# A change to a kernel

A Trainium2 kernel in raw Bass. Each change is traced through the code before it is run; then its result is given, and at the end why.

## The inputs

From the reference program:

~~~python
kernel_name = 'mk_seq_postln_d1_jaxref_r8_ddb7d6'
~~~

The reference program's inputs, by name, type and shape:

~~~text
L0_attn_x: float32 [2, 1024, 128]
L0_attn_norm_m_w: float32 [128]
L0_attn_in_proj_w: float32 [512, 128]
L0_attn_conv_w: float32 [256, 1, 4]
L0_attn_conv_b: float32 [256]
L0_attn_x_proj_w: float32 [33, 256]
L0_attn_dt_w: float32 [256, 1]
L0_attn_dt_b: float32 [256]
L0_attn_A_log: float32 [256, 16]
L0_attn_D_skip: float32 [256]
L0_attn_out_proj_w: float32 [128, 256]
L0_attn_norm_attn_w: float32 [128]
L0_attn_q_w: float32 [128, 128]
L0_attn_k_w: float32 [64, 128]
L0_attn_v_w: float32 [64, 128]
L0_attn_o_w: float32 [128, 128]
L0_attn_norm_ffn_w: float32 [128]
L0_attn_gate_w: float32 [341, 128]
L0_attn_up_w: float32 [341, 128]
L0_attn_down_w: float32 [128, 341]
L0_ffn_w1: float32 [128, 512]
L0_ffn_b1: float32 [512]
L0_ffn_w2: float32 [512, 128]
L0_ffn_b2: float32 [128]
~~~

## The kernel

This version passes the check below. Parts that the changes do not touch are left out, as marked.

~~~python
import concourse.bass as bass
from concourse import mybir
from contextlib import ExitStack
BATCH, SEQ, D = 2, 1024, 128
DI, NSTATE, DCONV = 256, 16, 4
HEADS, KV, HD = 4, 2, 32
FFN, MLP = 341, 512
CT = 512
NC = SEQ // CT
NH = DI // 128
NS, DS = 4, 32
NG, DG = NSTATE // NS, DI // DS
QT = SEQ // 128
# ... lines 14 to 20 stand in the diff
          "less1": 1, "less2": 1}
def offsets(cols):
    at, out = 0, {}
    for name, n in cols.items():
        out[name] = (at, n)
        at += n
    return out, at
W_AT, W_ALL = offsets(W_COLS)
C_AT, C_ALL = offsets(C_COLS)
# ... lines 30 to 36 stand in the diff
    "brep_ready": 4, "crep_ready": 4, "brep_stored": 4, "crep0_stored": 2, "crep1_stored": 2,
    "drep_ready": 8, "durep_ready": 8, "decay_ready": 64, "drive_ready": 32, "state_ready": 64,
    "hc_ready": 32, "hc_summed": 64, "yskip_ready": 4, "y_ready": 4,
    "outproj_ready": 2, "h1_ready": 2, "xn2_ready": 2, "qk_ready": 2, "v_ready": 1, "v_stored": 1,
    "part1_ready": 2, "rest1_ready": 2, "part2_ready": 2, "part3_ready": 2,
    "stack_ready": 12, "stack_a_stored": 9, "stack_b_stored": 3,
    "scores_ready": 34,
    "max_ready": 32, "maxpart_ready": 4, "maxrow_a_stored": 2,
    "maxrow_b_stored": 2, "scorest_ready": 48, "probs_ready": 48, "pv_ready": 12, "probsum_ready": 8, "den_ready": 1, "logden_ready": 2,
    "rden_ready": 2, "attn_stored": 2,
    "oproj_ready": 2, "h2_ready": 2, "xn3_ready": 2,
# ... lines 48 to 52 left out
def build(nc, x, wts, cst, convw, b2, out):
# ... lines 54 to 57 left out
    with ctx:
        def sb(name, shape, dt=fp32):
            return ctx.enter_context(nc.sbuf_tensor(name, shape, dt))
        def sem(name):
            return ctx.enter_context(nc.semaphore(name))
        w_sb = sb("w_sb", [128, W_ALL])
        c_sb = sb("c_sb", [128, C_ALL])
        def W(name, a=0, b=None):
            at, n = W_AT[name]
            return w_sb[:, at + a:at + (n if b is None else b)]
        def C(name):
            at, n = C_AT[name]
# ... lines 70 to 76 stand in the diff
        wq_sb = sb("wq_sb", [128, D])
        wk_sb = sb("wk_sb", [128, HEADS, HD])
        wv_sb = sb("wv_sb", [128, KV * HD])
        wgate_sb = sb("wgate_sb", [128, FFN])
        wup_sb = sb("wup_sb", [128, FFN])
        wdown_sb = sb("wdown_sb", [128, 3, D])
        a_sb = sb("a_sb", [128, DG * NG])
        nega_sb = sb("nega_sb", [128, DG * NG])
        cbh_sb = sb("cbh_sb", [128, NH])
        dskh_sb = sb("dskh_sb", [128, NH])
        identb = sb("identb", [128, 128], bf16)
# ... lines 88 to 91 left out
        xn_sb = sb("xn_sb", [128, DCONV - 1 + SEQ])
        xs_sb = sb("xs_sb", [128, NC, NH, CT])
# ... lines 94 to 109 left out
        convw_sb = decay_sb[:, 0:2, :].rearrange("p a t -> p (a t)").rearrange("p (j d) -> p j d", j=DCONV)
        v_sb, th_sb = drive_sb, state_sb[:, 0:4, :]
# ... lines 112 to 137 left out
        s_sb = delta_sb[:, 0, :, :]
        ln1_sb = delta_sb[:, 1, :, :]
        gelu_sb = crep_sb
        stats_sb = sb("stats_sb", [128, QT, 6])
        mv_sb = sb("mv_sb", [128, QT, 2])
        lv_sb = sb("lv_sb", [128, QT])
        spare_sb = sb("spare_sb", [128, 1])
        rs2_sb = sb("rs2_sb", [128, QT])
        ps = ctx.enter_context(nc.psum_tensor("ps", [128, 8 * CT], fp32))
        def bank(k, a=0, b=CT, rows=slice(0, 128)):
            return ps[rows, k * CT + a:k * CT + b]
# ... lines 149 to 155 stand in the diff
        ROW_BANK = [4, 0]
        MEANSQ = [4, 5, 4, 2, 7, 7, 6, 7, 0, 1]
        loaded = sem("loaded")
        rest_loaded = sem("rest_loaded")
        consts_loaded = sem("consts_loaded")
        x_loaded = sem("x_loaded")
        out_free = sem("out_free")
        setup_dve = sem("setup_dve")
        setup_pool = sem("setup_pool")
        S = {name: sem(name) for name in SIGNALS}
        def twice(tile):
            return tile.rearrange("p (w t) -> p w t", w=1).to_broadcast([128, 2, CT])
        def turns(b):
            return lambda name, k: b * SIGNALS[name] + k
        def stack_target(u):
            c, m, pair = stack_unit(u)
            at = slice(c * CT, (c + 1) * CT)
            return kstack[0:96, m, :, at] if pair == 0 else qstack[0:96, m, 2 * pair - 2:2 * pair, at]
# ... lines 174 to 176 left out
        def _(sp):
# ... lines 178 to 180 left out
            sp.dma_start(convw_sb[:, :, :].rearrange("p j d -> p (j d)"),
                         convw.to_broadcast([128, DCONV * DI])).then_inc(loaded, 16)
# ... lines 183 to 192 left out
        def _(pool):
            nc.gpsimd.memset(xn_sb[:, 0:DCONV - 1], 0.0)
# ... lines 195 to 197 left out
            nc.gpsimd.tensor_scalar(wbc_sb[:, :, :, :],
                                    W("xp").rearrange("p (h n) -> p h n", h=NH)[:, :, 0:32]
                                    .rearrange("p h (a n) -> p h a n", a=1).to_broadcast([128, NH, 3, 32]),
                                    0.5, 1.0, ALU.mult, ALU.mult)
            for h in range(NH):
                nc.gpsimd.tensor_scalar(wdt_sb[:, h, :], W("xp", 33 * h + 32, 33 * h + 33).to_broadcast([128, 128]),
                                        0.5, 1.0, ALU.mult, ALU.mult)
            nc.gpsimd.tensor_scalar(dskh_sb[:, :], W("dsk"), 0.5, 1.0, ALU.mult, ALU.mult)
            pool.wait_ge(consts_loaded, 16)
            for n, scale in ((0, 0.5), (1, 1.0)):
                last = nc.gpsimd.tensor_scalar(selbc_sb[:, 16 * n:16 * n + 16, :],
                                               C("sum")[:, 16 * n:16 * n + 16].rearrange("p (n a) -> p n a", a=1)
                                               .to_broadcast([128, 16, 32]), scale, 1.0, ALU.mult, ALU.mult)
            last.then_inc(setup_pool, 1)
            pool.wait_ge(rest_loaded, 16)
            pool.wait_ge(consts_loaded, 16)
            nc.gpsimd.tensor_scalar(wout_sb[:, :, :].rearrange("p h n -> p (h n)"), W("out"), 0.5, 1.0, ALU.mult,
                                    ALU.mult)
            nc.gpsimd.tensor_scalar(wq_sb[:, :], W("q"), W("na"), float(HD) ** -0.5, ALU.mult, ALU.mult)
            nc.gpsimd.tensor_scalar(wk_sb[:, :, :].rearrange("p (k r) d -> p k r d", k=KV),
                                    W("k").rearrange("p (k a d) -> p k a d", k=KV, a=1)
                                    .to_broadcast([128, KV, HEADS // KV, HD]), W("na"), 1.0, ALU.mult, ALU.mult)
            nc.gpsimd.tensor_scalar(wv_sb[:, :], W("v"), W("na"), 1.0, ALU.mult, ALU.mult)
            nc.gpsimd.tensor_scalar(wgate_sb[:, :], W("gate"), W("nf"), 1.0, ALU.mult, ALU.mult)
            nc.gpsimd.tensor_scalar(wup_sb[:, :], W("up"), W("nf"), 1.0, ALU.mult, ALU.mult)
            nc.gpsimd.tensor_scalar(wdown_sb[:, :, :].rearrange("p h n -> p (h n)"), W("down"), 0.5, 1.0, ALU.mult,
                                    ALU.mult)
            nc.gpsimd.tensor_copy(identb[:, :], C("ident"))
            nc.gpsimd.tensor_copy(maskb[:, :], C("mask")).then_inc(setup_pool, 1)
            with pool.Fori(0, BATCH) as b:
                count = turns(b)
                pool.wait_ge(S["delta_ready"], count("delta_ready", 2))
                nc.gpsimd.tensor_tensor(du_sb[:, 1, :, :], delta_sb[:, 1, :, :], xs_sb[:, 1, :, :],
                                        ALU.mult).then_inc(S["du1_ready"], 1)
                for k in range(32):
# ... lines 233 to 241 left out
                    nc.gpsimd.tensor_tensor(hc_sb[:, slot:slot + 2, :], state_sb[:, st:st + 2, :],
                                            twice(crep_sb[:, c, ng, :]), ALU.mult).then_inc(S["hc_ready"], 1)
                for c in range(NC):
                    at = slice(c * CT, (c + 1) * CT)
                    pool.wait_ge(S["part2_ready"], count("part2_ready", c + 1))
                    nc.gpsimd.tensor_tensor(part_sb[2][:, :, at], rest_sb[:, c, :, :], part_sb[1][:, :, at],
                                            ALU.subtract).then_inc(S["part3_ready"], 1)
                for c in range(NC):
                    pool.wait_ge(S["ln1_ready"], count("ln1_ready", c + 1))
                    nc.gpsimd.tensor_tensor(s_sb[:, c, :], ln1_sb[:, c, :], b2_sb[:, :].to_broadcast([128, CT]),
                                            ALU.add).then_inc(S["ln1bias_ready"], 1)
        @block.scalar
        def _(act):
# ... lines 255 to 257 left out
            def rstd(count, k, eps):
                act.wait_ge(S["meansq_ready"], count("meansq_ready", k + 1))
                nc.scalar.activation(log_sb[:, k % 2, :], bank(MEANSQ[k]), ACT.Ln,
                                     bias=eps_sb[:, eps:eps + 1]).then_inc(S["log_ready"], 1)
                act.wait_ge(S["log_ready"], count("log_ready", k + 1))
                nc.scalar.activation(rstd_sb[:, k % 2, :], log_sb[:, k % 2, :], ACT.Exp,
                                     scale=-0.5).then_inc(S["rstd_ready"], 1)
            def first_squares(x_loads, k):
                act.wait_ge(x_loaded, x_loads)
                for c in range(NC):
                    squares(x_sb[:, c * CT:(c + 1) * CT], k + c)
            act.preload_act_table_set(LN_EXP)
            first_squares(16, 0)
            for c in range(NC):
                rstd(turns(0), c, 0)
            with act.Fori(0, BATCH) as b:
                count = turns(b)
                act.wait_ge(loaded, 32)
# ... lines 276 to 287 stand in the diff
                                         scale=0.5).then_inc(S["tanh_ready"], 1)
                def bc_part1(c):
                    act.wait_ge(S["bcraw_ready"], count("bcraw_ready", c + 1))
                    nc.scalar.activation(bc1_sb[0:96, c, :], bank(XPROJ_BANK[c], rows=slice(0, 96)),
                                         ACT.Copy).then_inc(S["bc1_ready"], 1)
                def bc_part2(c):
                    act.wait_ge(S["bcrest_ready"], count("bcrest_ready", c + 1))
                    nc.scalar.activation(bc2_sb[0:96, c, :], bcrest_sb[0:96, c, :],
                                         ACT.Copy).then_inc(S["bc2_ready"], 1)
                def abs_exp(c, between):
# ... lines 298 to 301 left out
                    nc.scalar.activation(e_sb[:, c, :, :], l_sb[:, c, :, :], ACT.Exp,
                                         scale=-1.0).then_inc(S["expabs_ready"], 1)
                def log1p(c):
                    act.wait_ge(S["expabs_ready"], count("expabs_ready", c + 1))
                    nc.scalar.activation(l_sb[:, c, :, :], e_sb[:, c, :, :], ACT.Ln,
                                         bias=C("ones")[:, 0:1]).then_inc(S["log1p_ready"], 1)
                def store_b(k):
                    c, g = k // 2, 2 * (k % 2)
                    act.wait_ge(S["brep_ready"], count("brep_ready", k + 1))
                    nc.scalar.activation(brep_sb[:, c, g:g + 2, :], banks(B_BANK[k], 2),
                                         ACT.Copy).then_inc(S["brep_stored"], 1)
                def store_c1(k):
# ... lines 314 to 326 stand in the diff
                store_b(1)
                abs_exp(1, bc_part1)
                bc_part2(1)
                log1p(1)
                act.preload_act_table_set("exp_and_others")
                act.wait_ge(out_free, 16 * b + 16)
                act.wait_ge(S["nega_ready"], count("nega_ready", 1))
                for i in range(64):
                    pr, c, ng, s = scan_tile(i)
                    if ng == 0:
# ... lines 337 to 340 left out
                    nc.scalar.activation(decay_sb[:, i % NDEC, :], bank(s), ACT.Exp,
                                         scale=nega_sb[:, col:col + 1]).then_inc(S["decay_ready"], 1)
                    if i == 1:
                        store_b(2)
                        tanh_z(5)
# ... lines 346 to 350 left out
                    if i == 9:
                        tanh_z(6)
                    if i == 16:
                        tanh_z(7)
# ... lines 355 to 395 left out
                def inverse_sum(c):
# ... lines 397 to 402 left out
                    nc.scalar.activation(rden_sb[:, c, :], log_sb[:, c, :], ACT.Exp,
                                         scale=-1.0).then_inc(S["rden_ready"], 1)
# ... lines 405 to 417 left out
                        rstd(count, 4, 0)
                inverse_sum(1)
                def gate_tanh(u):
                    rows = slice(0, FM[u % 3])
                    act.wait_ge(S["gateup_ready"], count("gateup_ready", u + 1))
                    if u >= 4:
                        act.wait_ge(S["gsilu_ready"], count("gsilu_ready", u - 3))
                    nc.scalar.activation(th_sb[rows, u % 4, :], bank(2 * (u % 3), rows=rows), ACT.Tanh,
                                         scale=0.5).then_inc(S["gtanh_ready"], 1)
                act.preload_act_table_set("exp_and_others")
# ... lines 428 to 438 stand in the diff
                    act.wait_ge(S["centered_ready"], count("centered_ready", c + 1))
                    squares(bank(c), 6 + c)
                for c in range(NC):
                    rstd(count, 6 + c, 1)
                for u in range(8):
                    m = u % MM
                    if u == 4:
                        first_squares(16 * b + 32, 8)
                    act.wait_ge(S["mlp_ready"], count("mlp_ready", u + 1))
                    nc.scalar.activation(gelu_sb[:, u // MM, m, :], bank(2 + u % 4), ACT.Gelu,
                                         bias=W("b1", m, m + 1)).then_inc(S["gelu_ready"], 1)
# ... lines 450 to 453 left out
                nc.scalar.activation(lv_sb[:, :], mv_sb[:, :, 1], ACT.Ln,
                                     bias=eps_sb[:, 1:2]).then_inc(S["logvar_ready"], 1)
                act.wait_ge(S["logvar_ready"], count("logvar_ready", 1))
                nc.scalar.activation(rs2_sb[:, :], lv_sb[:, :], ACT.Exp,
                                     scale=-0.5).then_inc(S["rstd2_ready"], 1)
        @block.vector
        def _(dve):
            nc.vector.memset(kstack[96:98, 0, :, :], 1.0)
            dve.wait_ge(loaded, 32)
            nc.vector.tensor_scalar(win_sb[:, :], W("in"), W("nm"), None, ALU.mult).then_inc(setup_dve, 1)
# ... lines 464 to 470 stand in the diff
                dve.wait_ge(x_loaded, x_loads)
                for c in range(NC):
                    dve.wait_ge(S["rstd_ready"], count("rstd_ready", k + c + 1))
                    nc.vector.tensor_tensor(xn_sb[:, DCONV - 1 + c * CT:DCONV - 1 + (c + 1) * CT],
                                            x_sb[:, c * CT:(c + 1) * CT], rstd_sb[:, c, :],
                                            ALU.mult).then_inc(S["xn_ready"], 1)
            first_norm(turns(0), 16, 0)
# ... lines 478 to 490 stand in the diff
                def dt(c):
                    dve.wait_ge(S["dtraw_ready"], count("dtraw_ready", c + 1))
                    for h in range(NH):
                        nc.vector.tensor_scalar(dt_sb[:, c, h, :], bank(XPROJ_BANK[c] + 1), W("dtw", h, h + 1),
                                                W("dtb", h, h + 1), ALU.mult, ALU.add).then_inc(S["dtpre_ready"], 1)
                def bc_rest(c):
                    dve.wait_ge(S["bc1_ready"], count("bc1_ready", c + 1))
                    nc.vector.scalar_tensor_tensor(out=bcrest_sb[0:96, c, :], in0=bc1_sb[0:96, c, :],
                                                   scalar=C("less1")[0:96, :],
                                                   in1=bank(XPROJ_BANK[c], rows=slice(0, 96)), op0=ALU.mult,
                                                   op1=ALU.add).then_inc(S["bcrest_ready"], 1)
                def bc_parts(c):
                    dve.wait_ge(S["bc2_ready"], count("bc2_ready", c + 1))
                    nc.vector.scalar_tensor_tensor(out=bc_sb[0:96, c, :], in0=bc2_sb[0:96, c, :],
                                                   scalar=C("less2")[0:96, :], in1=bcrest_sb[0:96, c, :],
                                                   op0=ALU.mult, op1=ALU.add).then_inc(S["bcparts_ready"], 1)
# ... lines 507 to 510 left out
                def round_u(c):
                    dve.wait_ge(S["expabs_ready"], count("expabs_ready", c + 1))
                    nc.vector.tensor_scalar(u_sb[:, c, :, :], e_sb[:, c, :, :], 1.0, None,
                                            ALU.add).then_inc(S["u_ready"], 1)
                def residue(c):
                    dve.wait_ge(S["u_ready"], count("u_ready", c + 1))
                    nc.vector.scalar_tensor_tensor(out=u_sb[:, c, :, :], in0=u_sb[:, c, :, :], scalar=-1.0,
                                                   in1=e_sb[:, c, :, :], op0=ALU.add,
                                                   op1=ALU.subtract).then_inc(S["resid_ready"], 1)
                def relu_log(c):
                    dve.wait_ge(S["log1p_ready"], count("log1p_ready", c + 1))
                    nc.vector.scalar_tensor_tensor(out=delta_sb[:, c, :, :], in0=dt_sb[:, c, :, :], scalar=0.0,
                                                   in1=l_sb[:, c, :, :], op0=ALU.max,
                                                   op1=ALU.add).then_inc(S["relulog_ready"], 1)
                def delta(c):
                    dve.wait_ge(S["relulog_ready"], count("relulog_ready", c + 1))
                    nc.vector.tensor_tensor(delta_sb[:, c, :, :], delta_sb[:, c, :, :], u_sb[:, c, :, :],
# ... lines 528 to 542 stand in the diff
                dve.wait_ge(S["delta_ready"], count("delta_ready", 1))
                nc.vector.tensor_tensor(du_sb[:, 0, :, :], delta_sb[:, 0, :, :], xs_sb[:, 0, :, :],
                                        ALU.mult).then_inc(S["du0_ready"], 1)
                store_c0(0)
                bc_rest(1)
                store_c0(1)
                round_u(1)
                bc_parts(1)
                residue(1)
                def drive(k):
                    _, c, ng, _ = scan_tile(2 * k)
# ... lines 554 to 560 left out
                    nc.vector.tensor_tensor(drive_sb[:, slot:slot + 2, :], banks(DU_BANK[k // 4 % 2], 2),
                                            twice(brep_sb[:, c, ng, :]), ALU.mult).then_inc(S["drive_ready"], 1)
                def finish_y(k):
                    h, c = k // NC, k % NC
                    dve.wait_ge(S["hc_summed"], count("hc_summed", 32 * h + 8 * c + 24))
                    nc.vector.scalar_tensor_tensor(out=y_sb[:, c, h, :], in0=xs_sb[:, c, h, :],
                                                   scalar=dskh_sb[:, h:h + 1], in1=bank(4 + c), op0=ALU.mult,
                                                   op1=ALU.add).then_inc(S["yskip_ready"], 1)
                    dve.wait_ge(S["yskip_ready"], count("yskip_ready", k + 1))
                    nc.vector.tensor_tensor(y_sb[:, c, h, :], y_sb[:, c, h, :], zs_sb[:, c, h, :],
                                            ALU.mult).then_inc(S["y_ready"], 1)
                def add_mamba(c):
                    dve.wait_ge(S["outproj_ready"], count("outproj_ready", c + 1))
                    nc.vector.tensor_tensor(h1_sb[:, c * CT:(c + 1) * CT], x_sb[:, c * CT:(c + 1) * CT], bank(2 + c),
                                            ALU.add).then_inc(S["h1_ready"], 1)
                drive(0)
                for i in range(64):
# ... lines 578 to 589 left out
                    nc.vector.tensor_tensor_scan(state_sb[:, i % NST, :], decay_sb[:, i % NDEC, :],
                                                 drive_sb[:, i % NDRV, :], first,
                                                 ALU.mult, ALU.add).then_inc(S["state_ready"], 1)
# ... lines 593 to 602 left out
                def attention_norm(c):
                    dve.wait_ge(S["rstd_ready"], count("rstd_ready", 2 + c + 1))
                    nc.vector.tensor_tensor(xn2_sb[:, c * CT:(c + 1) * CT], h1_sb[:, c * CT:(c + 1) * CT],
                                            rstd_sb[:, c, :], ALU.mult).then_inc(S["xn2_ready"], 1)
# ... lines 607 to 633 left out
                def weighted_values(c):
                    dve.wait_ge(S["rden_ready"], count("rden_ready", c + 1))
                    nc.vector.tensor_tensor(attn_sb[:, c * CT:(c + 1) * CT], rden_sb[:, c, :], bank(6),
                                            ALU.mult).then_inc(S["attn_stored"], 1)
                for n in range(QT * HEADS):
                    K = (n // HEADS + 1) * 128
                    dve.wait_ge(S["scores_ready"], count("scores_ready", n + n // 18 + 1))
                    nc.vector.tensor_reduce(negmax_sb[:, n:n + 1], ps[:, scores_bank(n) * CT:scores_bank(n) * CT + K], AX.X,
# ... lines 642 to 655 left out
                def add_attention(c):
                    dve.wait_ge(S["oproj_ready"], count("oproj_ready", c + 1))
                    nc.vector.tensor_tensor(h2_sb[:, c * CT:(c + 1) * CT], h1_sb[:, c * CT:(c + 1) * CT],
                                            bank(OPROJ_BANK[c]), ALU.add).then_inc(S["h2_ready"], 1)
                def swiglu_norm(c):
                    dve.wait_ge(S["rstd_ready"], count("rstd_ready", 4 + c + 1))
                    nc.vector.tensor_tensor(xn2_sb[:, c * CT:(c + 1) * CT], h2_sb[:, c * CT:(c + 1) * CT],
                                            rstd_sb[:, c, :], ALU.mult).then_inc(S["xn3_ready"], 1)
                def swiglu(u):
# ... lines 665 to 667 left out
                    nc.vector.scalar_tensor_tensor(out=v_sb[rows, u % 4, :], in0=th_sb[rows, u % 4, :], scalar=1.0,
                                                   in1=bank(2 * (u % 3), rows=rows), op0=ALU.add,
                                                   op1=ALU.mult).then_inc(S["gsilu_ready"], 1)
                    dve.wait_ge(S["gsilu_ready"], count("gsilu_ready", u + 1))
                    nc.vector.tensor_tensor(swi_sb[rows, c, m, :], v_sb[rows, u % 4, :],
                                            bank(2 * (u % 3) + 1, rows=rows), ALU.mult).then_inc(S["swiglu_ready"], 1)
                def add_residuals(c):
                    dve.wait_ge(S["down_ready"], count("down_ready", c + 1))
                    nc.vector.tensor_tensor(s_sb[:, c, :], h2_sb[:, c * CT:(c + 1) * CT], bank(6 + c),
                                            ALU.add).then_inc(S["h3_ready"], 1)
                    dve.wait_ge(S["h3_ready"], count("h3_ready", c + 1))
                    nc.vector.tensor_tensor(s_sb[:, c, :], s_sb[:, c, :], x_sb[:, c * CT:(c + 1) * CT],
                                            ALU.add).then_inc(S["sum_ready"], 1)
                weighted_values(0)
                for g in range(4, 12):
                    _, _, _, q0 = st_unit(4 * g)
                    probs = pt_sb[:, g % 2, :, q0:CT]
                    dve.wait_ge(S["probs_ready"], count("probs_ready", 4 * g + 4))
                    if g == 4:
                        nc.vector.tensor_copy(probsum_sb[:, :, :], probs).then_inc(S["probsum_ready"], 1)
                    else:
                        dve.wait_ge(S["probsum_ready"], count("probsum_ready", g - 4))
                        nc.vector.tensor_tensor(probsum_sb[:, :, q0:CT], probsum_sb[:, :, q0:CT], probs,
                                                ALU.add).then_inc(S["probsum_ready"], 1)
                    if g == 5:
                        add_attention(0)
                    if g == 9:
                        swiglu_norm(0)
# ... lines 696 to 702 stand in the diff
                    swiglu(u)
                add_residuals(1)
                for c in range(NC):
                    dve.wait_ge(S["rstd_ready"], count("rstd_ready", 6 + c + 1))
                    nc.vector.tensor_tensor(ln1_sb[:, c, :], rstd_sb[:, c, :], bank(c),
                                            ALU.mult).then_inc(S["ln1_ready"], 1)
                for t in range(QT):
                    dve.wait_ge(S["mlpout_ready"], count("mlpout_ready", t // 4 + 1))
                    nc.vector.bn_stats(stats_sb[:, t, :], bank(6 + t // 4, (t % 4) * 128, (t % 4) * 128 + 128)
                                       ).then_inc(S["stats_ready"], 1)
                dve.wait_ge(S["stats_ready"], count("stats_ready", QT))
# ... lines 714 to 720 left out
                for t in range(QT):
                    last = nc.vector.tensor_scalar(out_sb[:, t, :],
                                                   bank(6 + t // 4, (t % 4) * 128, (t % 4) * 128 + 128),
                                                   mv_sb[:, t, 0:1], rs2_sb[:, t:t + 1], ALU.subtract, ALU.mult)
                last.then_inc(S["out_ready"], 1)
        @block.tensor
        def _(pe):
            mm = nc.tensor.matmul
            def meansq(count, k):
                pe.wait_ge(S["square_ready"], count("square_ready", k + 1))
                mm(bank(MEANSQ[k]), C("mean"), sq_sb[:, k % 2, :], start=True,
                   stop=True).then_inc(S["meansq_ready"], 1)
            pe.wait_ge(consts_loaded, 16)
            for c in range(NC):
                meansq(turns(0), c)
            with pe.Fori(0, BATCH) as b:
                count = turns(b)
# ... lines 738 to 756 stand in the diff
                    pe.wait_ge(S["gated_ready"], count("gated_ready", 2 * c + 2))
                    for h in range(NH):
                        last = mm(bank(XPROJ_BANK[c] + 1), wdt_sb[:, h, :], xs_sb[:, c, h, :], start=(h == 0),
                                  stop=(h == NH - 1))
                    last.then_inc(S["dtraw_ready"], 1)
                def x_proj_bc(c):
                    for h in range(NH):
                        last = mm(bank(XPROJ_BANK[c], rows=slice(0, 96)),
                                  wbc_sb[:, h, :, :].rearrange("p a n -> p (a n)"), xs_sb[:, c, h, :],
                                  start=(h == 0), stop=(h == NH - 1))
                    last.then_inc(S["bcraw_ready"], 1)
                def spread_b(k):
                    c = k // 2
                    if k == 0:
                        pe.wait_ge(S["gated_ready"], count("gated_ready", 5))
# ... lines 772 to 775 left out
                    for w in range(2):
                        n = 4 * (2 * (k % 2) + w)
                        last = mm(bank(B_BANK[k] + w), selbc_sb[0:96, n:n + 4, :].rearrange("p n r -> p (n r)"),
                                  bc_sb[0:96, c, :], start=True, stop=True)
                    last.then_inc(S["brep_ready"], 1)
                def spread_c(k):
                    c = k // 2
                    if k == 0:
                        pe.wait_ge(S["dtpre_ready"], count("dtpre_ready", 2))
                    if k == 1:
                        pe.wait_ge(S["crep0_stored"], count("crep0_stored", 1))
                    if k >= 2:
                        pe.wait_ge(S["brep_stored"], count("brep_stored", k + 1))
                    for w in range(2):
                        n = 16 + 4 * (2 * (k % 2) + w)
# ... lines 791 to 802 stand in the diff
                spread_b(1)
                spread_c(0)
                x_proj_bc(1)
                def spread(q, k, src, ready):
                    pr, c, _, _ = scan_tile(8 * q)
                    for s in range(2):
                        h, j = (2 * pr + s) // 4, (2 * pr + s) % 4
                        last = mm(bank(k + s), C("selD")[:, 128 * j:128 * j + 128], src[:, c, h, :], start=True,
                                  stop=True)
                    last.then_inc(S[ready], 1)
                def out_proj(c):
# ... lines 814 to 817 left out
                    for h in range(NH):
                        last = mm(bank(2 + c), wout_sb[:, h, :], y_sb[:, c, h, :], start=(h == 0), stop=(h == NH - 1))
                    last.then_inc(S["outproj_ready"], 1)
                def qk(c):
# ... lines 822 to 825 left out
                    mm(bank(2 * c), wq_sb[:, :], xn2, start=True, stop=True)
                    mm(bank(2 * c + 1), wk_sb[:, :, :].rearrange("p a n -> p (a n)"), xn2, start=True,
                       stop=True).then_inc(S["qk_ready"], 1)
                def values():
                    pe.wait_ge(S["stack_a_stored"], count("stack_a_stored", 8))
                    for t in range(QT):
                        last = mm(bank(4, 64 * t, 64 * t + 64), xn2_sb[:, t * 128:(t + 1) * 128], wv_sb[:, :],
                                  start=True, stop=True)
                    last.then_inc(S["v_ready"], 1)
# ... lines 835 to 842 left out
                in_proj(5)
# ... lines 844 to 849 left out
                for i in range(64):
# ... lines 851 to 857 left out
                    if i == 4:
                        in_proj(6)
                    if i == 6:
                        in_proj(7)
# ... lines 862 to 871 left out
                    if i == 8:
                        pe.wait_ge(S["gated_ready"], count("gated_ready", 8))
# ... lines 874 to 876 left out
                    mm(bank(4 + c, rows=slice(32 * j, 32 * j + 32)), C("sum"), hc_sb[:, i % NHC, :],
# ... lines 878 to 880 left out
                def scores(n):
# ... lines 882 to 897 left out
                    for k0 in range(0, K, CT):
                        k1 = min(k0 + CT, K)
                        mm(bank(scores_bank(n) + k0 // CT, 0, k1 - k0), qstack[0:96, 0, h, i * 128:(i + 1) * 128],
                           kstack[0:96, 0, h // 2, k0:k1], start=True, stop=(k1 < K))
                    mm(bank(scores_bank(n) + k0 // CT, k1 - k0 - 128, k1 - k0), identb[:, :], maskb[:, :],
                       start=False, stop=True).then_inc(S["scores_ready"], 1)
                def max_rows(c):
# ... lines 905 to 908 left out
                    for h in range(HEADS):
                        for i in range(4):
                            last = mm(bank(ROW_BANK[c] + h, i * 128, (i + 1) * 128, rows=slice(96, 98)),
                                      maxpart_sb[:, c, i * HEADS + h, :], identb[:, :], start=True, stop=True)
                    last.then_inc(S["scores_ready"], 1)
                def scores_t(v):
# ... lines 915 to 928 left out
                    at = slice(c * CT + q0, (c + 1) * CT)
                    mm(o, kstack[0:98, 0, h // 2, j * 128:(j + 1) * 128], qstack[0:98, 0, h, at], start=True,
                       stop=False)
                    last = mm(o, kstack[0:96, 1, h // 2, j * 128:(j + 1) * 128], qstack[0:96, 1, h, at], start=False,
                              stop=(j < 4 * c))
                    if j >= 4 * c:
                        last = mm(bank(st_bank(v), q0, q0 + 128), maskb[:, :], identb[:, :], start=False, stop=True)
                    last.then_inc(S["scorest_ready"], 1)
                def weighted(g):
# ... lines 938 to 941 left out
                    for k in (6, 7) if c == 0 else (6,):
                        for h in range(HEADS):
                            kv = h // (HEADS // KV)
                            last = mm(bank(k, q0, CT, rows=slice(32 * h, 32 * h + 32)),
                                      vt_sb[:, j, kv * HD:(kv + 1) * HD] if k == 6 else C("ones")[:, 0:32],
                                      pt_sb[:, g % 2, h, q0:CT], start=(j == 0), stop=(j == 4 * c + 3))
                    last.then_inc(S["pv_ready"], 1)
                def stack(u):
# ... lines 950 to 954 left out
                    for e in range(2):
                        row = 64 * e if pair == 0 else 64 * (pair - 1) + 32 * e
                        rows = slice(row, row + 32)
                        for g, n in enumerate(parts[m]):
                            last = mm(bank(4 + 2 * (u % 2) + e, rows=slice(32 * g, 32 * g + 32)), identb[:, rows],
                                      part_sb[n][:, which, c * CT:(c + 1) * CT], start=True, stop=True)
                    last.then_inc(S["stack_ready"], 1)
                def o_proj(c):
                    pe.wait_ge(S["attn_stored"], count("attn_stored", c + 1))
                    mm(bank(OPROJ_BANK[c]), W("o"), attn_sb[:, c * CT:(c + 1) * CT], start=True,
                       stop=True).then_inc(S["oproj_ready"], 1)
                def gate_up(u):
# ... lines 967 to 972 left out
                    mm(bank(2 * (u % 3), rows=rows), wgate_sb[:, m * 128:m * 128 + FM[m]], xn3, start=True, stop=True)
                    mm(bank(2 * (u % 3) + 1, rows=rows), wup_sb[:, m * 128:m * 128 + FM[m]], xn3, start=True,
                       stop=True).then_inc(S["gateup_ready"], 1)
                def down(c):
                    for m in range(3):
                        pe.wait_ge(S["swiglu_ready"], count("swiglu_ready", 3 * c + m + 1))
                        last = mm(bank(6 + c), wdown_sb[0:FM[m], m, :], swi_sb[0:FM[m], c, m, :], start=(m == 0),
                                  stop=(m == 2))
                    last.then_inc(S["down_ready"], 1)
                def center(c):
                    pe.wait_ge(S["sum_ready"], count("sum_ready", c + 1))
                    mm(bank(c), C("center"), s_sb[:, c, :], start=True,
# ... lines 985 to 1016 left out
                for h in range(HEADS):
                    last = mm(bank(7, rows=slice(32 * h, 32 * h + 32)), C("ones")[:, 0:32], probsum_sb[:, h, :],
                              start=True, stop=True)
                last.then_inc(S["den_ready"], 1)
# ... lines 1021 to 1034 left out
                for u in range(8):
# ... lines 1036 to 1039 left out
                    mm(bank(2 + u % 4), W("w1", m * 128, (m + 1) * 128), ln1_sb[:, c, :], start=True,
# ... lines 1041 to 1043 left out
                for c in range(NC):
                    pe.wait_ge(S["gelu_ready"], count("gelu_ready", MM * (c + 1)))
                    pe.wait_ge(S["ln1bias_ready"], count("ln1bias_ready", c + 1))
                    for t in range(4):
                        o = bank(6 + c, t * 128, (t + 1) * 128)
                        for m in range(MM):
                            mm(o, gelu_sb[:, c, m, t * 128:(t + 1) * 128], W("w2", m * 128, (m + 1) * 128),
                               start=(m == 0), stop=False)
                        last = mm(o, s_sb[:, c, t * 128:(t + 1) * 128], C("ident"), start=False, stop=True)
                    last.then_inc(S["mlpout_ready"], 1)
# ... lines 1054 to 1070 left out
def kernel(**inputs):
    import numpy as np
    import concourse.bacc as bacc
    from concourse.bass_utils import run_bass_kernel_spmd
    f = {k.replace("L0_", ""): np.asarray(v) for k, v in inputs.items()}
    def halves(a, n):
        return a.reshape(n, 128, -1).transpose(1, 0, 2).reshape(128, -1)
    down = np.zeros((384, D), np.float32)
    down[:FFN] = f["attn_down_w"].T
    alog = f["attn_A_log"].reshape(DG, DS, NG, NS).transpose(3, 1, 0, 2).reshape(128, DG * NG)
    parts = {
        "in": f["attn_in_proj_w"].T, "xp": halves(f["attn_x_proj_w"].T, 2), "out": halves(f["attn_out_proj_w"].T, 2),
        "q": f["attn_q_w"].T, "k": f["attn_k_w"].T, "v": f["attn_v_w"].T, "o": f["attn_o_w"].T,
# ... lines 1084 to 1090 stand in the diff
    wts = np.ascontiguousarray(np.concatenate([parts[k] for k in W_COLS], axis=1))
    p, q = np.arange(128)[:, None], np.arange(128)[None, :]
    eye = (p == q).astype(np.float32)
    consts = {
        "ident": eye, "center": eye - np.float32(1 / 128), "mean": np.full((128, 128), 1 / 128, np.float32),
        "selD": np.concatenate([(p % 32 == q % 32) & (p // 32 == j) for j in range(4)], axis=1),
        "sum": (p % 32 == np.arange(32)[None, :]).astype(np.float32),
        "mask": np.where(q > p, np.float32(-1e30), np.float32(0)),
        "ones": np.ones((128, 128), np.float32),
        "less1": -(p // 32 >= 1).astype(np.float32), "less2": -(p // 32 >= 2).astype(np.float32),
    }
    cst = np.ascontiguousarray(np.concatenate([consts[k] for k in C_COLS], axis=1).astype(np.float32))
    arrays = {
        "x": np.ascontiguousarray(f["attn_x"].reshape(BATCH * SEQ, D).T), "wts": wts, "cst": cst,
        "convw": np.ascontiguousarray(f["attn_conv_w"][:, 0, :].T.reshape(1, -1)), "b2": f["ffn_b2"].reshape(D, 1),
# ... lines 1106 to 1111 left out
    return np.ascontiguousarray(r.results[0]["out"].transpose(1, 0, 2)).reshape(BATCH, SEQ, D)
~~~

## The check

Each version is built for the chip and then run in the instruction-level simulator with its race detector on. The run must end, and the outputs must be finite and agree with the reference within bounds. A version can fail by a data race, a semaphore race, a deadlock, NaN or inf, wrong values, a read of memory that it has not written, or a refusal by the build. The simulator fills memory that was never written with NaN and refuses most reads of bytes that still belong to an earlier tile.

## Change 1, to the kernel above

~~~diff
--- before.py
+++ after.py
@@ -14,7 +14,7 @@
 FM = [128, 128, FFN - 256]
 MM = MLP // 128
 EPS_RMS, EPS_LN = 1e-6, 1e-5
-W_COLS = {"in": 512, "xp": 2 * 33, "nm": 1, "na": 1, "nf": 1, "cb": 2, "dtw": 2, "dtb": 2, "dsk": 2,
+W_COLS = {"in": 512, "xp": 2 * 33, "nm": 1, "na": 1, "nf": 1, "cb": 2, "taps": DCONV, "dtw": 2, "dtb": 2, "dsk": 2,
           "b1": 4, "alog": 32, "out": 256, "q": 128, "k": 64, "v": 64, "o": 128, "gate": FFN,
           "up": FFN, "down": 384, "w1": 512, "w2": 512}
 C_COLS = {"ident": 128, "center": 128, "mean": 128, "selD": 4 * 128, "sum": 32, "mask": 128, "ones": 128,
@@ -30,7 +30,7 @@
 W_FIRST = W_AT["out"][0]
 SIGNALS = {
     "a_ready": 1, "nega_ready": 1, "square_ready": 8, "meansq_ready": 8, "log_ready": 8, "rstd_ready": 8, "xn_ready": 2,
-    "inproj_ready": 8, "tanh_ready": 8, "gated_ready": 8,
+    "inproj_ready": 8, "tap_ready": 2 * DCONV, "tanh_ready": 8, "gated_ready": 8,
     "dtraw_ready": 2, "bcraw_ready": 2, "bc1_ready": 2, "bcrest_ready": 2, "bc2_ready": 2, "bcparts_ready": 2,
     "dtpre_ready": 4, "abs_ready": 2, "expabs_ready": 2, "log1p_ready": 2,
     "u_ready": 2, "resid_ready": 2, "relulog_ready": 2, "delta_ready": 2, "du0_ready": 1, "du1_ready": 1,
@@ -70,7 +70,7 @@
             return c_sb[:, at:at + n]
         b2_sb = sb("b2_sb", [D, 1])
         win_sb = sb("win_sb", [128, 2 * DI])
-        wconv_sb = sb("wconv_sb", [128, DCONV, DI])
+        wconv_sb = sb("wconv_sb", [128, DCONV, 128])
         wbc_sb = sb("wbc_sb", [128, NH, 3, 32])
         wdt_sb = sb("wdt_sb", [128, NH, 128])
         wout_sb = sb("wout_sb", [128, NH, D])
@@ -149,7 +149,9 @@
         DU_BANK = [2, 6]
         XPROJ_BANK = [4, 6]
         B_BANK, C_BANK = [2, 0, 6, 6], [4, 4, 6, 6]
-        IN_BANK = [0, 1, 2, 3, 2, 5, 5, 5]
+        IN_BANK = [0, 1, 3, 2, 0, 5, 5, 5]
+        TANH_AT = [0, 1, 2, 4]
+        X_ORDER = [1, 0, 3, 2]
         def banks(k, n, rows=slice(0, 128)):
             return ps[rows, k * CT:(k + n) * CT].rearrange("p (w t) -> p w t", w=n)
         OPROJ_BANK = [7, 6]
@@ -276,12 +278,17 @@
                 nc.scalar.activation(a_sb[:, :], W("alog"), ACT.Exp).then_inc(S["a_ready"], 1)
                 act.preload_act_table_set("exp_and_others")
                 act.wait_ge(setup_dve, N_SETUP_DVE)
-                def tanh_x(u):
-                    act.wait_ge(S["inproj_ready"], count("inproj_ready", u + 1))
-                    half = u % 2
-                    nc.scalar.activation(v_sb[:, u, :], bank(IN_BANK[u]), ACT.Identity, bias=W("cb", half, half + 1))
-                    nc.scalar.activation(th_sb[:, u, :], bank(IN_BANK[u]), ACT.Tanh, scale=0.5,
-                                         bias=cbh_sb[:, half:half + 1]).then_inc(S["tanh_ready"], 1)
+                def tanh_x(n):
+                    u = X_ORDER[n]
+                    if u % 2:
+                        act.wait_ge(S["tap_ready"], count("tap_ready", DCONV * (u // 2 + 1)))
+                        nc.scalar.activation(th_sb[:, u, :], v_sb[:, u, :], ACT.Tanh,
+                                             scale=0.5).then_inc(S["tanh_ready"], 1)
+                    else:
+                        act.wait_ge(S["inproj_ready"], count("inproj_ready", n + 1))
+                        nc.scalar.activation(v_sb[:, u, :], bank(IN_BANK[u]), ACT.Identity, bias=W("cb", 0, 1))
+                        nc.scalar.activation(th_sb[:, u, :], bank(IN_BANK[u]), ACT.Tanh, scale=0.5,
+                                             bias=cbh_sb[:, 0:1]).then_inc(S["tanh_ready"], 1)
                 def tanh_z(u):
                     act.wait_ge(S["inproj_ready"], count("inproj_ready", u + 1))
                     nc.scalar.activation(zs_sb[:, u // 2 - 2, u % 2, :], bank(IN_BANK[u]), ACT.Tanh,
@@ -314,13 +321,14 @@
                     act.wait_ge(S["crep_ready"], count("crep_ready", k + 1))
                     nc.scalar.activation(crep_sb[:, 1, 2 * (k % 2):2 * (k % 2) + 2, :], banks(C_BANK[k], 2),
                                          ACT.Copy).then_inc(S["crep1_stored"], 1)
-                for u in range(3):
-                    tanh_x(u)
+                for n in range(2):
+                    tanh_x(n)
                 act.wait_ge(consts_loaded, 16)
                 abs_exp(0, bc_part1)
                 bc_part2(0)
+                tanh_x(2)
+                tanh_z(4)
                 tanh_x(3)
-                tanh_z(4)
                 act.preload_act_table_set(LN_EXP)
                 log1p(0)
                 store_b(0)
@@ -428,11 +436,10 @@
                 gate_tanh(0)
                 swiglu_squares(1)
                 gate_tanh(1)
-                gate_tanh(2)
                 act.preload_act_table_set(LN_EXP)
                 rstd(count, 5, 0)
                 act.preload_act_table_set("exp_and_others")
-                for u in range(3, 6):
+                for u in range(2, 6):
                     gate_tanh(u)
                 act.preload_act_table_set(LN_EXP)
                 for c in range(NC):
@@ -464,7 +471,7 @@
             nc.vector.tensor_scalar(cbh_sb[:, :], W("cb"), 0.5, None, ALU.mult).then_inc(setup_dve, 1)
             dve.wait_ge(setup_dve, 2)
             for j in range(DCONV):
-                last = nc.vector.tensor_tensor(wconv_sb[:, j, :], win_sb[:, 0:DI], convw_sb[:, j, :], ALU.mult)
+                last = nc.vector.tensor_tensor(wconv_sb[:, j, :], win_sb[:, 0:128], convw_sb[:, j, 0:128], ALU.mult)
             last.then_inc(setup_dve, 1)
             assert N_SETUP_DVE == 3
             def first_norm(count, x_loads, k):
@@ -478,13 +485,29 @@
             with dve.Fori(0, BATCH) as b:
                 count = turns(b)
                 dve.wait_ge(setup_pool, 2)
-                def gate_x(u):
-                    dve.wait_ge(S["tanh_ready"], count("tanh_ready", u + 1))
+                def convolve(c, taps):
+                    for j in taps:
+                        back = DCONV - 1 - j
+                        lo = back if c == 0 else 0
+                        v = v_sb[:, 2 * c + 1, lo:CT]
+                        at = IN_BANK[2 * c + 1] * CT
+                        raw = ps[:, at + lo - back:at + CT - back]
+                        if back == 0:
+                            dve.wait_ge(S["inproj_ready"], count("inproj_ready", 2 * c + 1))
+                            nc.vector.tensor_scalar(v, raw, W("taps", j, j + 1), W("cb", 1, 2), ALU.mult,
+                                                    ALU.add).then_inc(S["tap_ready"], 1)
+                        else:
+                            dve.wait_ge(S["tap_ready"], count("tap_ready", DCONV * c + back))
+                            nc.vector.scalar_tensor_tensor(out=v, in0=raw, scalar=W("taps", j, j + 1), in1=v,
+                                                           op0=ALU.mult, op1=ALU.add).then_inc(S["tap_ready"], 1)
+                def gate_x(n):
+                    u = X_ORDER[n]
+                    dve.wait_ge(S["tanh_ready"], count("tanh_ready", TANH_AT[n] + 1))
                     nc.vector.scalar_tensor_tensor(out=xs_sb[:, u // 2, u % 2, :], in0=th_sb[:, u, :], scalar=1.0,
                                                    in1=v_sb[:, u, :], op0=ALU.add,
                                                    op1=ALU.mult).then_inc(S["gated_ready"], 1)
                 def gate_z(u):
-                    dve.wait_ge(S["tanh_ready"], count("tanh_ready", u + 1))
+                    dve.wait_ge(S["tanh_ready"], count("tanh_ready", 4 if u == 4 else u + 1))
                     zs = zs_sb[:, u // 2 - 2, u % 2, :]
                     nc.vector.scalar_tensor_tensor(out=zs, in0=zs, scalar=1.0, in1=bank(IN_BANK[u]), op0=ALU.add,
                                                    op1=ALU.mult).then_inc(S["gated_ready"], 1)
@@ -528,15 +551,19 @@
                                             ALU.subtract).then_inc(S["delta_ready"], 1)
                 dve.wait_ge(S["a_ready"], count("a_ready", 1))
                 nc.vector.tensor_scalar(nega_sb[:, :], a_sb[:, :], -1.0, None, ALU.mult).then_inc(S["nega_ready"], 1)
-                for u in range(3):
-                    gate_x(u)
+                convolve(0, (3, 2, 1, 0))
+                gate_x(0)
+                gate_x(1)
+                convolve(1, (3, 2))
                 dt(0)
+                convolve(1, (1, 0))
                 bc_rest(0)
                 round_u(0)
-                gate_x(3)
                 residue(0)
+                gate_x(2)
                 bc_parts(0)
                 gate_z(4)
+                gate_x(3)
                 relu_log(0)
                 dt(1)
                 delta(0)
@@ -696,7 +723,7 @@
                 weighted_values(1)
                 add_attention(1)
                 for u in range(6):
-                    if u == 3:
+                    if u == 2:
                         swiglu_norm(1)
                     if u == 4:
                         add_residuals(0)
@@ -738,19 +765,20 @@
                 pe.wait_ge(setup_dve, N_SETUP_DVE)
                 def in_proj(u):
                     c, half = u // 2 % 2, u % 2
-                    pe.wait_ge(S["xn_ready"], count("xn_ready", 2 if u else 1))
+                    pe.wait_ge(S["xn_ready"], count("xn_ready", 1 if u == 1 else 2))
                     if u == 4:
-                        pe.wait_ge(S["tanh_ready"], count("tanh_ready", 3))
+                        pe.wait_ge(S["tanh_ready"], count("tanh_ready", 2))
                     if u == 5:
                         pe.wait_ge(S["crep0_stored"], count("crep0_stored", 2))
                     if u > 5:
                         pe.wait_ge(S["gated_ready"], count("gated_ready", u))
-                    if u < 4:
+                    if u in (0, 2):
                         for j in range(DCONV):
-                            last = mm(bank(IN_BANK[u]), wconv_sb[:, j, half * 128:(half + 1) * 128],
-                                      xn_sb[:, c * CT + j:c * CT + j + CT], start=(j == 0), stop=(j == DCONV - 1))
+                            last = mm(bank(IN_BANK[u]), wconv_sb[:, j, :], xn_sb[:, c * CT + j:c * CT + j + CT],
+                                      start=(j == 0), stop=(j == DCONV - 1))
                     else:
-                        last = mm(bank(IN_BANK[u]), win_sb[:, DI + half * 128:DI + (half + 1) * 128],
+                        at = 128 if u < 4 else DI + half * 128
+                        last = mm(bank(IN_BANK[u]), win_sb[:, at:at + 128],
                                   xn_sb[:, DCONV - 1 + c * CT:DCONV - 1 + (c + 1) * CT], start=True, stop=True)
                     last.then_inc(S["inproj_ready"], 1)
                 def x_proj_dt(c):
@@ -791,12 +819,12 @@
                         last = mm(bank(C_BANK[k] + w), selbc_sb[0:96, n:n + 4, :].rearrange("p n r -> p (n r)"),
                                   bc_sb[0:96, c, :], start=True, stop=True)
                     last.then_inc(S["crep_ready"], 1)
-                for u in range(3):
-                    in_proj(u)
+                for n in range(3):
+                    in_proj(X_ORDER[n])
                 pe.wait_ge(setup_pool, 2)
                 x_proj_dt(0)
                 x_proj_bc(0)
-                in_proj(3)
+                in_proj(X_ORDER[3])
                 in_proj(4)
                 x_proj_dt(1)
                 spread_b(0)
@@ -1084,7 +1112,7 @@
         "gate": f["attn_gate_w"].T, "up": f["attn_up_w"].T, "down": halves(down, 3),
         "w1": f["ffn_w1"], "w2": halves(f["ffn_w2"], 4),
         "nm": f["attn_norm_m_w"][:, None], "na": f["attn_norm_attn_w"][:, None], "nf": f["attn_norm_ffn_w"][:, None],
-        "cb": f["attn_conv_b"].reshape(2, 128).T, "dtw": f["attn_dt_w"].reshape(2, 128).T,
+        "cb": f["attn_conv_b"].reshape(2, 128).T, "taps": f["attn_conv_w"][128:, 0, :], "dtw": f["attn_dt_w"].reshape(2, 128).T,
         "dtb": f["attn_dt_b"].reshape(2, 128).T, "dsk": f["attn_D_skip"].reshape(2, 128).T,
         "b1": f["ffn_b1"].reshape(4, 128).T, "alog": alog,
     }
~~~

### Trace

1. The hunks, in order.
   - `W_COLS` gains `"taps": DCONV`, four columns ahead of `"out"`.
   - `SIGNALS` gains `tap_ready`, 8 per turn.
   - `wconv_sb` shrinks to `[128, DCONV, 128]`.
   - `IN_BANK` becomes `[0, 1, 3, 2, 0, 5, 5, 5]`; `TANH_AT` and `X_ORDER` are new.
   - ACT: `tanh_x(n)` is indexed by position. Odd u reads `v_sb`; even u reads its bank. The calls become n = 0, 1, then 2, `tanh_z(4)`, n = 3.
   - ACT: `gate_tanh(2)` moves after `rstd(count, 5, 0)`.
   - DVE: the `wconv_sb` setup covers only half 0. `convolve`, a new `gate_x`, a new wait in `gate_z`, and a new call order are added.
   - DVE: `swiglu_norm(1)` moves to `u == 2`.
   - PE: `in_proj` has new waits, an unconvolved odd half, and issue order 1, 0, 3, 2, 4.
   - Host: `parts` gains `taps`.

2. Taps data. The host gives `f["attn_conv_w"][128:, 0, :]`, shape [128, 4], which matches four columns of `W_COLS`. `W("taps", j, j + 1)` gives a [128, 1] scalar. The `W_COLS` entry lies before `"out"`, so `W_FIRST` shifts along with it. DVE already waits on `loaded` at 32 before it uses `W("in")`, which lies in the same leading part. The new bytes therefore have a writer under this name.

3. `wconv_sb`. The setup writes `wconv_sb[:, j, :]` from `win_sb[:, 0:128]` and `convw_sb[:, j, 0:128]`, 128 columns each. The only printed readers are `in_proj(0)` and `in_proj(2)`, with `wconv_sb[:, j, :]`. The shapes agree. The odd halves use `win_sb[:, 128:256]`, because `at = 128 if u < 4`.

4. `inproj_ready`. PE issues u = 1, 0, 3, 2, 4, so the counts are 1, 2, 3, 4, 5.
   - `convolve(0)` waits for `2 * 0 + 1 = 1`, which is u = 1; `convolve(1)` waits for 3, which is u = 3.
   - `tanh_x(1)` (u = 0) waits for 2, and `tanh_x(3)` (u = 2) waits for 4.
   - `tanh_z(4)` waits for 5. Each count names the right producer.

5. Does `convolve` read the right columns? For c = 0, j = 0: `back` = 3, `lo` = 3, `v` is columns 3 to 511, and `raw` starts at bank 1 column 0 and ends at column 508. For c = 1, j = 0: `lo` = 0 and `at` = 2 * 512 = 1024, so `raw` spans 1021 to 1532. Its first three columns are the last three of bank 1, which hold u = 1, chunk 0. That is the intended history, and bank 1 is next written by `spread_b(1)`, after `spread_b(0)`, whose wait is at `gated_ready` 5. The `back == 0` tap initialises all 512 columns and adds the bias. Each later tap waits `tap_ready` at 4c + back, so 1, 2, 3 for c = 0 and 5, 6, 7 for c = 1. The same-engine read-after-write is therefore guarded by a semaphore. Each instruction takes one tensor input from PSUM and the other from SBUF, which the Trainium skill's PSUM page permits (at most one PSUM tensor input per VectorE instruction).

6. `tanh_ready`. ACT increments run: n = 0 (u = 1) gives 1, n = 1 (u = 0) gives 2, n = 2 (u = 3) gives 3, `tanh_z(4)` gives 4, n = 3 (u = 2) gives 5. `TANH_AT = [0, 1, 2, 4]` makes `gate_x` wait for 1, 2, 3, 5, and `gate_z(4)` waits for 4. All match. Odd u waits `tap_ready` 4 or 8, that is, the whole convolution.

7. Bank reuse by `in_proj(4)`. It writes bank 0 after `tanh_ready` 2. The second increment is the Tanh of u = 0, the last reader of bank 0; the Identity stands ahead of it on the ScalarE queue, which the Trainium skill's PSUM page calls strict FIFO. This closes the bank.

8. Could the new order hang? `gate_z(4)` needs `tanh_z(4)`, which needs `in_proj(4)`. PE reaches `in_proj(4)` after `x_proj_dt(0)` (which waits on `gated_ready` 2), `x_proj_bc(0)` and `in_proj(2)`. DVE gives those two gates right after `convolve(0)`. ACT's `abs_exp(0, bc_part1)` needs `dt(0)`, which DVE issues between the halves of `convolve(1)`; the printed lines close no loop here.

9. `gated_ready`. DVE's order is now `gate_x(0)`, `gate_x(1)`, `gate_x(2)`, `gate_z(4)`, `gate_x(3)`. The increments are:
   - 1: u = 1, writing `xs_sb[:, 0, 1, :]`
   - 2: u = 0, writing `xs_sb[:, 0, 0, :]`
   - 3: u = 3, writing `xs_sb[:, 1, 1, :]`
   - 4: `gate_z(4)`, writing `zs_sb[:, 0, 0, :]`
   - 5: u = 2, writing `xs_sb[:, 1, 0, :]`

   In the previous version `gate_x(3)` preceded `gate_z(4)`, so count 4 meant all four x units.

10. Which waits depend on that meaning? `x_proj_dt(c)` is unchanged: `pe.wait_ge(S["gated_ready"], count("gated_ready", 2 * c + 2))`. For c = 0 this is 2, and both chunk-0 units are done. For c = 1 it is 4, and that count arrives with `gate_z(4)`. The loop then issues, for h = 0, `mm(..., wdt_sb[:, 0, :], xs_sb[:, 1, 0, :], start=True)`. Those bytes are written by `gate_x(3)`, which DVE issues after `gate_z(4)`.

11. Does anything else order that read? Just before `x_proj_dt(1)` PE runs `in_proj(2)` and `in_proj(4)`, whose waits are `xn_ready` 2 and `tanh_ready` 2. Neither reaches `gate_x(3)`, which needs `tanh_ready` 5. `spread_b(0)`, with its wait at 5, comes after `x_proj_dt(1)` on PE, and `x_proj_bc(1)` comes later still. Nothing printed orders the read after the write. In the first turn the semaphore reaches 4 while `gate_x(3)` has still to execute, so the matmul may start on columns that DVE has yet to write. In the second turn it would meet the first turn's values there.

12. `spread_b(0)` writes banks 2 and 3 after `gated_ready` 5. That count follows `tanh_ready` 5, so ACT's reads of bank 3 are over, and DVE's own reads of bank 2 came earlier. This place holds. Later, `in_proj(u)` for u > 5 waits for u; the counts from 6 on come after all five gates, so the swap does not disturb them.

13. The swiglu reorder: `gate_tanh(2)` now follows `rstd(count, 5, 0)`, and DVE takes `swiglu_norm(1)` at `u == 2`, before `swiglu(2)`. That norm waits `rstd_ready` 6, which ACT gives without needing `gate_tanh(2)`. The PE side of this stretch is among the lines left out, and no fault shows in the printed lines.

14. Weighing. The expected failure is the PE read of `xs_sb[:, 1, 0, :]` in `x_proj_dt(1)` against the DVE write in `gate_x(3)`: the semaphore value 4 now signals `gate_z(4)`. The missing order exists on every schedule. Unwritten bytes or NaN in the first turn would be a consequence of the same race; a data race is the forecast first report.

Verdict before the run: it fails with a data race (chance of passing: 3 in 100).

### Result

The version failed with a data race.

~~~text
RaceCondition: Single-core race (core 0)
READ(xs_sb) without proper synchronization with prior op WRITE(xs_sb) which is DVE instruction #29, but this READ is only synchronized with DVE instructions through #28.
Prior Instruction I-1171 : DVE TensorScalarPtr wait:S[tanh_ready]>=R[DVE_tmp_1137] out=[dt.float32@xs_sb_set+1024:[[2048, 128], [1, 512]]] in=[dt.float32@state_sb_set+1024:[[6144, 128], [1, 512]], 1, dt.float32@drive_sb_set+1024:[[2048, 128], [1, 512]]] op0=AluOpType.add reverse0=False op1=AluOpType.mult reverse1=False apply_transpose=False is_tensor_scalar_addr=False is_scalar_tensor_tensor=True is_tensor_tensor_scan=False negate_second_output=False  update:S[gated_ready]++1
Current Instruction I-2099 :  PE Matmult wait:S[gated_ready]>=R[PE_tmp_2096] out=[dt.float32@ps_set+3584:[[4096, 128], [1, 512]]] in=[dt.float32@xs_sb_set+1024:[[2048, 128], [1, 512]], dt.float32@wdt_sb_set:[[256, 128], [1, 128]]] start_tensor_calc=True stop_tensor_calc=False tile_size=(128, 128) tile_position=(0, 0) 
~~~

## Trying a fix

Steps 9 to 11 found it: DVE #29, I-1171, is `gate_x(3)` writing `xs_sb` at 1024, and Matmult I-2099 is `x_proj_dt(1)`, satisfied by `gate_z(4)` at #28. It needs `gated_ready` 5. Likewise, `in_proj(1)`, now at `xn_ready` 1, likely overruns the `Ln` reading bank `MEANSQ[9]`.

~~~diff
--- before.py
+++ after.py
@@ -767,4 +767,6 @@
                     c, half = u // 2 % 2, u % 2
                     pe.wait_ge(S["xn_ready"], count("xn_ready", 1 if u == 1 else 2))
+                    if u == 1:
+                        pe.wait_ge(S["log_ready"], count("log_ready", 2))
                     if u == 4:
                         pe.wait_ge(S["tanh_ready"], count("tanh_ready", 2))
@@ -783,5 +785,5 @@
                     last.then_inc(S["inproj_ready"], 1)
                 def x_proj_dt(c):
-                    pe.wait_ge(S["gated_ready"], count("gated_ready", 2 * c + 2))
+                    pe.wait_ge(S["gated_ready"], count("gated_ready", 3 * c + 2))
                     for h in range(NH):
                         last = mm(bank(XPROJ_BANK[c] + 1), wdt_sb[:, h, :], xs_sb[:, c, h, :], start=(h == 0),
~~~

Counts 2 and 5 cover both units of each chunk, and `gate_x(3)` needs nothing from `x_proj_dt(1)`, so no loop forms. In the second turn `log_ready` 8b + 2 puts the bank 1 write after its `Ln` read; the `xn_ready` 1 start of chunk 0 stays. Neither wait adds an increment. The left-out PE waits and the swiglu reorder remain the main risk, a moderate one. Chance of passing: 83 in 100.

The patched version passed the check.

The run confirms that both added orders build, end and pass; it was not run on a chip. Waiting for the fifth `gated_ready` increment cures the reported race. The `log_ready` hunk was not run alone, and its fault, which rests on a guess at the left-out `rstd` calls, is not proven. Waiting for `xn_ready` 2 there would serve too, since it follows the second chunk's `rstd`.

## Why change 1 failed

The deciding rule is in the code and the message: a semaphore count orders only the increments it includes. Before the change every x gate came ahead of `gate_z(4)`, so 4 covered them all.

The second, likely fault follows the same rule. `xn_ready` 1 follows only the first chunk's `rstd`. Before the change `in_proj(1)` waited for 2, which covered ACT's read of bank 1.

The Trainium skill's architecture page says engines run in parallel and synchronize only through semaphores, so a chip could read old bytes too; not run there.

The trace in hindsight. The forecast was right. Steps 9 to 11 decided it, and the message confirms their pair. Step 5 is loose where it says that each instruction takes its other tensor input from SBUF, since the first tap, a `tensor_scalar`, has only the PSUM one.

The trace left a second, likely fault unseen: steps 4 and 7 never compare `MEANSQ` with the new issue order. With `[..., 0, 1]`, meansq 9 sits in bank 1, which the next turn's `in_proj(1)`, now issued first, overwrites. The patched version guards that write, but no run showed the fault on its own. Steps 8 and 13 lean on left-out lines of `abs_exp` and of PE; the patched version passed with both orders in place, so neither hid a failure that the check finds.

To carry over. When a change reorders producers that share one counting semaphore, or the first users of PSUM banks, recount every wait on it, changed or not, and check that each bank's next writer waits for its last reader, across the turn boundary too.
